# A change to a kernel

A Trainium2 kernel in Tile for eight cores. Each change is traced through the code before it is run; then its result is given, and at the end why.

## The inputs

From the reference program:

~~~python
kernel_name = 'mk_decoder_postln_d1_seqx_r4_13d3c4'
~~~

The reference program's inputs, by name, type and shape, before any split over the cores:

~~~text
x: bfloat16 [4, 1024, 256]
ctx_1024: bfloat16 [4, 154, 256]
L0_attn_A_log: bfloat16 [64]
L0_attn_B: bfloat16 [64, 256]
L0_attn_C: bfloat16 [256, 64]
L0_attn_D: bfloat16 [256]
L0_attn_delta: bfloat16 [256]
L0_attn_gamma: bfloat16 [256]
L0_attn_beta: bfloat16 [256]
L0_attn_freq_align: bfloat16 [256]
L0_attn_reward: bfloat16 [256]
L0_xattn_Wq: bfloat16 [256, 256]
L0_xattn_Wkv: bfloat16 [256, 512]
L0_xattn_Wout: bfloat16 [256, 256]
L0_xattn_bout: bfloat16 [256]
L0_ffn_w1_w: bfloat16 [1024, 256]
L0_ffn_w1_s: bfloat16 [1024]
L0_ffn_w2_w: bfloat16 [1024, 256]
L0_ffn_w2_s: bfloat16 [1024]
L0_ffn_h1_w: bfloat16 [1024, 1024]
L0_ffn_h1_s: bfloat16 [1024]
L0_ffn_h2_w: bfloat16 [1024, 1024]
L0_ffn_h2_s: bfloat16 [1024]
L0_ffn_w3_w: bfloat16 [256, 1024]
L0_ffn_w3_s: bfloat16 [256]
~~~

## The kernel

This version passes the check below. Parts that the changes do not touch are left out, as marked.

~~~python
import numpy as np
import ml_dtypes
import concourse.tile as tile
from concourse import bass, mybir
from concourse.kernels.custom_comms.mesh import (
    tile_mesh_allgather_device,
    tile_mesh_alltoall_device,
)
ACT = mybir.ActivationFunctionType
ALU = mybir.AluOpType
F32 = mybir.dt.float32
BF = mybir.dt.bfloat16
ALL = ("core_a", "core_b", "hbm")
# ... lines 14 to 19 stand in the diff
        "L0_attn_C": (ALL, None),
        "L0_attn_D": (ALL,),
        "L0_attn_freq_align": (ALL,),
        "L0_attn_reward": (ALL,),
        "L0_ffn_w1_w": (ALL, None),
        "L0_ffn_w2_w": (ALL, None),
        "L0_ffn_h1_w": (None, ALL),
        "L0_ffn_h2_w": (None, ALL),
        "L0_ffn_w3_w": (None, ALL),
    }
def kernel(tc, ins, outs):
    nc = tc.nc
    out = outs[0]
    x = ins["x"]
    ctx = ins["ctx_1024"]
    pid = nc.partition_id()
    bidx = pid // 2
    par = pid % 2
    bf16 = ml_dtypes.bfloat16
    k = np.arange(P)[:, None]
# ... lines 40 to 45 stand in the diff
        wp = st.enter_context(tc.sbuf_pool(name="work", bufs=4))
        ps = st.enter_context(tc.psum_pool(name="ps", bufs=2))
        ssm = ExitStack()
        sp_ = ssm.enter_context(tc.sbuf_pool(name="ssm", bufs=1))
        alog = cp.tile([64, 1], BF, name="alog")
        nc.sync.dma_start(out=alog[:], in_=ins["L0_attn_A_log"][:].unsqueeze(1))
        dl0 = cp.tile([64, 1], BF, name="dl0")
        nc.scalar.dma_start(out=dl0[:], in_=ins["L0_attn_delta"][0:1].partition_broadcast(64))
        u = sp_.tile([P, 4, 8, 32], BF, name="u")
        xv = x[:, :, bass.ds(pid * 32, 32)].rearrange("b (c p) d -> p (b c) d", p=P)
        uv = u[:].rearrange("p b c d -> p (b c) d")
        nc.sync.dma_start(out=uv[:, 0:16], in_=xv[:, 0:16])
        nc.gpsimd.dma_start(out=uv[:, 16:32], in_=xv[:, 16:32])
        ctn = cp.tile([32, 65], BF, name="ctn")
        nc.scalar.dma_start(out=ctn[:, 0:64], in_=ins["L0_attn_C"][:, :])
        nc.sync.dma_start(out=ctn[:, 64:65], in_=ins["L0_attn_D"][:].unsqueeze(1))
        fq = cp.tile([32, 1], BF, name="fq")
        nc.scalar.dma_start(out=fq[:], in_=ins["L0_attn_freq_align"][:].unsqueeze(1))
        rw = cp.tile([1, 32], BF, name="rw")
        nc.sync.dma_start(out=rw[:], in_=ins["L0_attn_reward"][:].unsqueeze(0))
        wtmp = cp.tile([1, 1], F32, name="wtmp")
        nc.vector.memset(wtmp[:], 0.0)
        nc.scalar.activation(out=wtmp[:], in_=wtmp[:], func=ACT.Exp)
        expo = sp_.tile([64, 256], F32, name="expo")
        nc.gpsimd.iota(expo[:, 0:128], [[-1, 128]], base=127, channel_multiplier=0, allow_small_or_imprecise_dtypes=True)
        nc.gpsimd.iota(expo[:, 128:256], [[1, 128]], base=1, channel_multiplier=0, allow_small_or_imprecise_dtypes=True)
        ident = cp.tile([P, P], BF, name="ident")
        nc.gpsimd.memset(ident[:], 1.0)
        nc.gpsimd.affine_select(
            out=ident[:], in_=ident[:], pattern=[[-1, P]], compare_op=ALU.is_equal, fill=0.0, base=0, channel_multiplier=1
# ... lines 76 to 79 left out
        e0 = sp_.tile([1, P], BF, name="e0")
        nc.vector.memset(e0[:], 0.0)
        nc.vector.memset(e0[:, 0:1], 1.0)
# ... lines 83 to 86 left out
        gam = cp.tile([P, 256], BF, name="gam")
        nc.scalar.dma_start(out=gam[:], in_=ins["L0_attn_gamma"][:].partition_broadcast(P))
        bet = cp.tile([P, 256], BF, name="bet")
        nc.sync.dma_start(out=bet[:], in_=ins["L0_attn_beta"][:].partition_broadcast(P))
        xb = cp.tile([P, 8, 256], BF, name="xb")
        nc.sync.dma_start(
            out=xb[:],
            in_=x[bass.ds(bidx, 1), :, :].rearrange("o (c p) d -> p (o c) d", p=P),
        )
        w1n = cp.tile([P, 256], BF, name="w1n")
        nc.sync.dma_start(out=w1n[:], in_=ins["L0_ffn_w1_w"][:, :])
        w2n = cp.tile([P, 256], BF, name="w2n")
        nc.sync.dma_start(out=w2n[:], in_=ins["L0_ffn_w2_w"][:, :])
        h1n = cp.tile([P, 8, P], BF, name="h1n")
        nc.sync.dma_start(out=h1n[:], in_=ins["L0_ffn_h1_w"].rearrange("(o p) i -> p o i", p=P))
        h2n = cp.tile([P, 8, P], BF, name="h2n")
        nc.sync.dma_start(out=h2n[:], in_=ins["L0_ffn_h2_w"].rearrange("(o p) i -> p o i", p=P))
        w3n = cp.tile([P, 2, P], BF, name="w3n")
        nc.sync.dma_start(out=w3n[:], in_=ins["L0_ffn_w3_w"].rearrange("(o p) i -> p o i", p=P))
        s3 = cp.tile([P, 256], BF, name="s3")
        nc.sync.dma_start(out=s3[:], in_=ins["L0_ffn_w3_s"][:].partition_broadcast(P))
        wkv = cp.tile([P, 2, 512], BF, name="wkv")
        nc.sync.dma_start(out=wkv[:], in_=ins["L0_xattn_Wkv"].rearrange("(k p) o -> p k o", p=P))
        wq = cp.tile([P, 2, 256], BF, name="wq")
        nc.sync.dma_start(out=wq[:], in_=ins["L0_xattn_Wq"].rearrange("(k p) o -> p k o", p=P))
# ... lines 112 to 117 stand in the diff
        nc.sync.dma_start(out=wo[:], in_=ins["L0_xattn_Wout"].rearrange("(k p) o -> p k o", p=P))
        bo = cp.tile([1, 256], BF, name="bo")
        nc.sync.dma_start(out=bo[:], in_=ins["L0_xattn_bout"][:].unsqueeze(0))
        sc = {}
        for nm in ("w1_s", "w2_s", "h1_s", "h2_s"):
            s = cp.tile([P, 8], BF, name="s" + nm)
            nc.sync.dma_start(out=s[:], in_=ins["L0_ffn_" + nm].rearrange("(o p) -> p o", p=P))
            sc[nm] = s
        la = cp.tile([64, 1], F32, name="la")
        nc.scalar.activation(out=la[:], in_=alog[:], func=ACT.Exp)
        nc.vector.scalar_tensor_tensor(out=la[:], in0=la[:], scalar=-1.0, in1=dl0[:], op0=ALU.mult, op1=ALU.mult)
        nc.scalar.activation(out=rt[0:64, 0:128], in_=expo[:, 0:128], func=ACT.Exp, scale=la[:, 0:1])
        wt = sp_.tile([64, P], BF, name="wt")
        a128 = cp.tile([64, 1], F32, name="a128")
        nc.scalar.activation(out=a128[:], in_=la[:], func=ACT.Exp, scale=128.0)
        nc.scalar.activation(out=wt[:], in_=expo[:, 128:256], func=ACT.Exp, scale=la[:, 0:1])
        nc.vector.tensor_scalar(out=ctn[:], in0=ctn[:], scalar1=fq[:, 0:1], scalar2=None, op0=ALU.mult)
        cps = ps.tile([65, 32], BF, name="cps", tag="mm")
        nc.tensor.transpose(cps[:], ctn[:], ident[0:32, 0:32])
        ctf = cp.tile([65, 32], BF, name="ctf")
        nc.vector.tensor_copy(out=ctf[:], in_=cps[:])
        vps = ps.tile([P, 64], BF, name="vps", tag="mm")
        nc.tensor.transpose(vps[:], rt[0:64, 0:128], ident[0:64, 0:64])
        vw = sp_.tile([P, 64], BF, name="vw")
        nc.vector.tensor_copy(out=vw[:], in_=vps[:])
        sps = ps.tile([64, 2, 512], F32, name="sps", tag="S")
# ... lines 144 to 148 left out
        for b in range(4):
            nc.vector.tensor_copy(out=rrow[:, :, b, 0, :], in_=rw[:].rearrange("o (h d) -> o h d", h=2))
        tt = sp_.tile([P, 32, P], BF, name="tt")
        for g in range(8):
            tp = ps.tile([P, 16, 32], F32, name="tp", tag=("mm", "pv")[g % 2])
            for i in range(16):
                p = g * 16 + i
                nc.tensor.matmul(tp[:, i, :], rt[:, 127 - p : 255 - p], ctf[:], start=True, stop=True)
            dst = tt[:, :, g * 16 : g * 16 + 16].rearrange("q d p -> q p d")
            if g in (2, 4, 6):
                nc.vector.tensor_copy(out=dst, in_=tp[:])
            else:
                nc.scalar.copy(out=dst, in_=tp[:])
        hst = sp_.tile([64, 8, 4, 32], F32, name="hst")
        sv = sps[:].rearrange("n h (b c d) -> n (h b) c d", b=2, c=8)
        for c in range(1, 8):
            if c == 1:
                nc.vector.tensor_copy(out=hst[:, c], in_=sv[:, :, 0, :])
            else:
                nc.vector.scalar_tensor_tensor(
                    out=hst[:, c], in0=hst[:, c - 1], scalar=a128[:, 0:1],
                    in1=sv[:, :, c - 1, :], op0=ALU.mult, op1=ALU.add,
                )
# ... lines 172 to 197 stand in the diff
        tile_mesh_alltoall_device(
            tc, rcv[:].rearrange("p r c d -> p r (c d)"), snd[:].rearrange("p r c d -> p r (c d)"),
            replica_groups=GROUPS,
        )
        ssm.close()
        fp = st.enter_context(tc.sbuf_pool(name="ffn", bufs=2))
        wTa = cp.tile([P, 512], BF, name="wTa")
        wTb = cp.tile([P, 1024], BF, name="wTb")
        wTc = cp.tile([P, 1280], BF, name="wTc")
        tp = ps.tile([P, 4, P], BF, name="wtp", tag="mm")
        for i in range(4):
            nc.tensor.transpose(tp[:, i, :], (w1n, w2n)[i // 2][:, (i % 2) * P : (i % 2) * P + P], ident[:])
        nc.vector.tensor_copy(out=wTa[:], in_=tp[:].rearrange("p a b -> p (a b)"))
        for src, dst in ((h1n, wTb), (h2n, wTc)):
            tp = ps.tile([P, 8, P], BF, name="wtp", tag="mm")
            for i in range(8):
                nc.tensor.transpose(tp[:, i, :], src[:, i, :], ident[:])
            nc.vector.tensor_copy(out=dst[:, 0:1024], in_=tp[:].rearrange("p a b -> p (a b)"))
        tp = ps.tile([P, 2, P], BF, name="wtp", tag="mm")
        for i in range(2):
            nc.tensor.transpose(tp[:, i, :], w3n[:, i, :], ident[:])
        nc.vector.tensor_tensor(out=wTc[:, 1024:1280], in0=tp[:].rearrange("p a b -> p (a b)"), in1=s3[:], op=ALU.mult)
        wAa = cp.tile([P, 8, 512], BF, name="wAa")
        wAb = cp.tile([P, 8, 1024], BF, name="wAb")
        wAc = cp.tile([P, 8, 1280], BF, name="wAc")
        for src, dst in ((wTa, wAa), (wTb, wAb), (wTc, wAc)):
            tile_mesh_allgather_device(tc, dst[:], src[:], "R p f -> S p R f", replica_groups=GROUPS)
        def w_lhsT(nm, kb, o):
            if nm == "w1_w":
                return wAa[:, o, kb * P : kb * P + P]
            if nm == "w2_w":
                return wAa[:, o, 256 + kb * P : 256 + kb * P + P]
            return (wAb if nm == "h1_w" else wAc)[:, kb, o * P : o * P + P]
        s1h = cp.tile([P, 8], F32, name="s1h")
        nc.gpsimd.tensor_scalar(out=s1h[:], in0=sc["w1_s"][:], scalar1=0.5, scalar2=None, op0=ALU.mult)
        s12 = cp.tile([P, 8], F32, name="s12")
        nc.gpsimd.tensor_tensor(out=s12[:], in0=s1h[:], in1=sc["w2_s"][:], op=ALU.mult)
        for nm in ("h1_s", "h2_s"):
            sf = cp.tile([P, 8], F32, name="f" + nm)
            nc.gpsimd.tensor_copy(out=sf[:], in_=sc[nm][:])
            sc[nm] = sf
        nhalf = cp.tile([P, 8], F32, name="nhalf")
        nc.gpsimd.memset(nhalf[:], -0.5)
        ones1 = cp.tile([1, P], BF, name="ones1")
        nc.gpsimd.memset(ones1[:], 1.0)
        zrow = cp.tile([1, 512], BF, name="zrow")
        nc.gpsimd.memset(zrow[:], 0.0)
        def ln_stats(src_list, n, name):
            mv = wp.tile([P, n, 2], F32, name="mv" + name, tag="mv")
            for i, s in enumerate(src_list):
                stt = wp.tile([P, 6], F32, name="st", tag="st")
                nc.vector.bn_stats(out=stt[:], in_=s)
                nc.vector.bn_aggr(out=mv[:, i, :], in_=stt[:])
            rs = wp.tile([P, n], F32, name="rs" + name, tag="rs")
            nc.vector.tensor_scalar(out=rs[:], in0=mv[:, :, 1], scalar1=EPS, scalar2=None, op0=ALU.add)
            nc.gpsimd.tensor_tensor(out=rs[:], in0=rs[:], in1=nhalf[:, 0:n], op=ALU.pow)
            return mv, rs
        def neg_mr(mv, rs, n):
            nm_ = wp.tile([P, n], F32, name="nmr", tag="nmr")
            nc.vector.scalar_tensor_tensor(
# ... lines 258 to 322 stand in the diff
        nc.vector.tensor_copy(out=va[:, 8, :, 0:16], in_=pv0[:].rearrange("p (h d) -> p h d", h=16))
        prv = ps.tile([32, 256], F32, name="prv", tag="mm")
        for kb in range(2):
            nc.tensor.matmul(prv[:], cxT[:, kb, 128:160], wkv[:, kb, 256:512], start=kb == 0, stop=kb == 1)
        rstage = cp.tile([32, 16, 17], BF, name="rstage")
        nc.gpsimd.memset(rstage[:], 0.0)
# ... lines 329 to 362 stand in the diff
            zb.append(cp.tile([P, 2, 512], BF, name=f"pb{i}"))
        lb = []
        for i in range(2):
# ... lines 366 to 383 stand in the diff
        cnt = [0]
        lcnt = [0]
        def attention(H):
            pv = [ps.tile([P, 16, 17], F32, name=f"pv{i}", tag="pv") for i in range(2)]
            for sl in range(2):
# ... lines 389 to 409 stand in the diff
                        pb = lb[lcnt[0] % 2]
                        lcnt[0] += 1
                    else:
# ... lines 413 to 429 stand in the diff
                            func=ACT.Exp, scale=0.25,
                        )
                        for a_, o in ((0, 64), (0, 128), (1, 64)):
                            nc.vector.tensor_tensor(
                                out=pb[:, :, a_, o : o + 64], in0=pb[:, :, a_, o : o + 64], in1=m1, op=ALU.mult
                            )
# ... lines 436 to 442 stand in the diff
                            )
# ... lines 444 to 474 stand in the diff
                nc.vector.reciprocal(out=rc[:], in_=pv[sl][:, :, 16])
                o_ = wp.tile([P, 256], BF, name="o_", tag="o_")
                nc.vector.tensor_tensor(
                    out=o_[:].rearrange("p (h d) -> p h d", h=16), in0=pv[sl][:, :, 0:16],
                    in1=rc[:].unsqueeze(2).to_broadcast([P, 16, 16]), op=ALU.mult,
                )
                otp = ps.tile([P, 2, P], BF, name="otp", tag="mm")
                for kb in range(2):
                    nc.tensor.transpose(otp[:, kb, :], o_[:, kb * P : kb * P + P], ident[:])
                oT = wp.tile([P, 2, P], BF, name="oT", tag="oT")
                nc.vector.tensor_copy(out=oT[:], in_=otp[:])
                pr2 = ps.tile([P, 256], F32, name="pr2", tag="mm")
                nc.tensor.matmul(pr2[:], ones1[:], bo[:], start=True, stop=False)
                for kb in range(2):
                    nc.tensor.matmul(pr2[:], oT[:, kb, :], wo[:, kb, :], start=False, stop=kb == 1)
                for kb in range(2):
                    nc.tensor.matmul(
                        pr2[:, kb * P : kb * P + P], xoT[:, kb, s * P : s * P + P], ident[:],
                        start=False, stop=True, skip_group_check=True,
                    )
                mv, rs = ln_stats([pr2[:]], 1, "c")
                nc.vector.tensor_scalar(
                    out=x2[:, s, :], in0=pr2[:], scalar1=mv[:, 0, 0:1], scalar2=rs[:, 0:1],
                    op0=ALU.subtract, op1=ALU.mult,
                )
                xtp = ps.tile([P, 2, P], BF, name="x2p", tag="mm")
# ... lines 501 to 511 stand in the diff
                            ab[:, wi, :], w_lhsT(nm, kb, o), xs[:, kb, :], start=kb == 0, stop=kb == 1
                        )
                th = fp.tile([P, 256], F32, name="th", tag="th")
                nc.scalar.activation(out=th[:], in_=ab[:, 0, :], func=ACT.Tanh, scale=s1h[:, o : o + 1])
                t1 = fp.tile([P, 256], F32, name="t1", tag="t1")
                nc.vector.scalar_tensor_tensor(
                    out=t1[:], in0=th[:], scalar=1.0, in1=ab[:, 0, :], op0=ALU.add, op1=ALU.mult
                )
# ... lines 520 to 539 stand in the diff
                    )
                fr = fp.tile([P, 256], F32, name="fr", tag="fr")
                nc.vector.tensor_tensor(out=fr[:], in0=pf[:], in1=x2[:, s, :], op=ALU.add)
                mv, rs = ln_stats([fr[:]], 1, "d")
                nc.vector.tensor_scalar(
# ... lines 545 to 563 stand in the diff
~~~

## The check

Each version is built for the chip and then run in the instruction-level simulator with its race detector on. The run must end, and the outputs must be finite and agree with the reference within bounds. A version can fail by a data race, a semaphore race, a deadlock, NaN or inf, wrong values, a read of memory that it has not written, or a refusal by the build. The simulator fills memory that was never written with NaN and refuses most reads of bytes that still belong to an earlier tile. Tile gives a tile its slot at its first write; tiles of one tag take their slots in the order in which the code first writes them, while other ready work may be reordered; a deadlock over slots is found when the kernel is built.

## Change 1, to the kernel above

~~~diff
--- before.py
+++ after.py
@@ -14,6 +14,7 @@
 GROUPS = [list(range(8))]
 P = 128
 EPS = 1e-5
+SAFE = 240.0
 def input_shard_spec():
     return {
         "ctx_1024": (("core_a", "core_b"), None, None),
@@ -40,6 +41,12 @@
     t = np.arange(64)[None, :]
     mask_np = np.stack([(2 * t + r - k >= 0) for r in range(2)], 1).astype(np.float32)
     mask_d = nc.inline_tensor(mask_np.astype(bf16), "mask_c")
+    qtk_np = np.stack([256 * np.arange(4)[None, :] + 2 * k + r for r in range(2)], 1).astype(np.float32)
+    qtk_d = nc.inline_tensor(qtk_np, "qtk_c")
+    k96 = np.arange(96)[:, None]
+    hm_d = nc.inline_tensor((k96 // 16 == np.arange(6)[None, :]).astype(np.float32), "hm_c")
+    hmk_np = np.stack([(6 * g + k96 // 16 == np.arange(16)[None, :]) for g in range(3)], 1).astype(np.float32)
+    hmk_d = nc.inline_tensor(hmk_np.astype(bf16), "hmk_c")
     from contextlib import ExitStack
     with ExitStack() as st:
         cp = st.enter_context(tc.sbuf_pool(name="const", bufs=1))
@@ -112,6 +119,12 @@
         cx = cp.tile([P, 2, 256], BF, name="cx")
         nc.sync.dma_start(out=cx[:, 0, :], in_=ctx[0, 0:128, :])
         nc.sync.dma_start(out=cx[0:26, 1, :], in_=ctx[0, 128:154, :])
+        qtk = cp.tile([P, 4], F32, name="qtk")
+        nc.gpsimd.dma_start(out=qtk[:], in_=qtk_d[:, bass.ds(par, 1), :].rearrange("k o t -> k (o t)"))
+        hmk = cp.tile([96, 3, 16], BF, name="hmk")
+        nc.gpsimd.dma_start(out=hmk[:], in_=hmk_d[:])
+        hm = cp.tile([96, 6], F32, name="hm")
+        nc.gpsimd.dma_start(out=hm[:], in_=hm_d[:])
         mask = cp.tile([P, 64], BF, name="mask")
         nc.sync.dma_start(out=mask[:], in_=mask_d[:, bass.ds(par, 1), :].rearrange("k o t -> k (o t)"))
         wo = cp.tile([P, 2, 256], BF, name="wo")
@@ -172,26 +185,26 @@
             nc.gpsimd.tensor_tensor(
                 out=hc[:, :, c, :], in0=hst[:, c], in1=ctf[0:64].unsqueeze(1).to_broadcast([64, 4, 32]), op=ALU.mult
             )
-        yps = ps.tile([P, 2, 32, 16], F32, name="yps", tag="S")
         snd = sp_.tile([P, 8, 8, 32], BF, name="snd")
+        sw = snd[:].rearrange("p (b r) c d -> p r b c d", r=2)
         for dh in range(2):
+            yps = ps.tile([P, 32, 16], F32, name="yps", tag="S")
             nc.tensor.matmul(
-                yps[:, dh].rearrange("p c d -> p (c d)"), e0[:],
+                yps[:].rearrange("p c d -> p (c d)"), e0[:],
                 rrow[:, dh].rearrange("o b c d -> o (b c d)"), start=True, stop=True,
             )
             for d in range(16):
                 nc.tensor.matmul(
-                    yps[:, dh, :, d], tt[:, dh * 16 + d, :],
+                    yps[:, :, d], tt[:, dh * 16 + d, :],
                     u[:, :, :, dh * 16 + d].rearrange("p b c -> p (b c)"),
                     start=False, stop=True, skip_group_check=True,
                 )
             nc.tensor.matmul(
-                yps[:, dh], wt[:],
+                yps[:], wt[:],
                 hc[:, :, :, dh * 16 : dh * 16 + 16].rearrange("n b c d -> n (b c) d"),
                 start=False, stop=True, skip_group_check=True,
             )
-            yv = yps[:, dh].rearrange("p (b c) d -> p b c d", c=8)
-            sw = snd[:].rearrange("p (b r) c d -> p r b c d", r=2)
+            yv = yps[:].rearrange("p (b c) d -> p b c d", c=8)
             nc.vector.tensor_copy(out=sw[:, 0, :, :, dh * 16 : dh * 16 + 16], in_=yv)
             nc.scalar.copy(out=sw[:, 1, :, :, dh * 16 : dh * 16 + 16], in_=yv)
         rcv = cp.tile([P, 8, 8, 32], BF, name="rcv")
@@ -258,65 +271,40 @@
                 out=nm_[:], in0=mv[:, :, 0], scalar=-1.0, in1=rs[:], op0=ALU.mult, op1=ALU.mult
             )
             return nm_
-        nc.vector.tensor_tensor(
+        nc.gpsimd.tensor_tensor(
             out=xb[:], in0=xb[:], in1=bet[:].unsqueeze(1).to_broadcast([P, 8, 256]), op=ALU.add
         )
-        x1T = cp.tile([P, 2, 1024], BF, name="x1T")
-        xoT = cp.tile([P, 2, 512], BF, name="xoT")
-        for s in range(4):
-            ysrc = [rcv[:, :, 2 * s + i, :] for i in range(2)]
-            mv, rs = ln_stats(ysrc, 2, "a")
-            nmr = neg_mr(mv, rs, 2)
-            z = wp.tile([P, 2, 256], BF, name="z", tag="z")
-            for i in range(2):
-                nc.scalar.activation(
-                    out=z[:, i, :].rearrange("p (r d) -> p r d", r=8), in_=ysrc[i], func=ACT.Identity,
-                    scale=rs[:, i : i + 1], bias=nmr[:, i : i + 1],
-                )
-            nc.vector.tensor_tensor(out=z[:], in0=z[:], in1=gam[:].unsqueeze(1).to_broadcast([P, 2, 256]), op=ALU.mult)
-            nc.vector.tensor_tensor(out=z[:], in0=z[:], in1=xb[:, 2 * s : 2 * s + 2, :], op=ALU.add)
-            mv, rs = ln_stats([z[:, 0, :], z[:, 1, :]], 2, "b")
-            nmr = neg_mr(mv, rs, 2)
-            x1 = wp.tile([P, 2, 256], BF, name="x1", tag="x1")
-            for i in range(2):
-                nc.scalar.activation(
-                    out=x1[:, i, :], in_=z[:, i, :], func=ACT.Identity,
-                    scale=rs[:, i : i + 1], bias=nmr[:, i : i + 1],
-                )
-            tp = ps.tile([P, 2, 256], BF, name="xtp", tag="mm")
-            for i in range(2):
-                for kb in range(2):
-                    nc.tensor.transpose(
-                        tp[:, kb, i * P : (i + 1) * P], x1[:, i, kb * P : (kb + 1) * P], ident[:]
-                    )
-            nc.vector.tensor_copy(out=x1T[:, :, 256 * s : 256 * s + 256], in_=tp[:])
-            nc.vector.tensor_copy(
-                out=xoT[:, :, 128 * s : 128 * s + 128], in_=x1T[:, :, bass.ds(par + 256 * s, 128, step=2)]
-            )
+        RG = [96, 96, 64]
         cxT = cp.tile([P, 2, 160], BF, name="cxT")
         nc.gpsimd.memset(cxT[:], 0.0)
+        kT = cp.tile([97, 3, 1024], BF, name="kT")
+        kcT = cp.tile([97, 3, 160], BF, name="kcT")
+        qT = cp.tile([96, 3, 512], BF, name="qT")
+        qm = cp.tile([97, 16, 512], BF, name="qm")
+        for tl in (kT, kcT):
+            nc.gpsimd.memset(tl[64:96, 2, :], 0.0)
+            nc.gpsimd.memset(tl[96:97, 0:2, :], 1.0)
+            nc.gpsimd.memset(tl[64:65, 2, :], 1.0)
+        nc.gpsimd.memset(qT[64:96, 2, :], 0.0)
+        nc.gpsimd.memset(qm[96:97, 0:12, :], 0.0)
+        nc.gpsimd.memset(qm[64:65, 12:16, :], 0.0)
+        va = cp.tile([P, 9, 16, 17], BF, name="va")
+        nc.gpsimd.memset(va[:, :, :, 16:17], 1.0)
+        vr = cp.tile([P, 4, 4, 17], BF, name="vr")
+        nc.gpsimd.memset(vr[:], 0.0)
+        kx = cp.tile([96, 3, 3], F32, name="kx")
+        qx = cp.tile([96, 3, 2], F32, name="qx")
         tp = ps.tile([P, 2, 160], BF, name="ctp", tag="mm")
         for kb in range(2):
             nc.tensor.transpose(tp[:, kb, 0:128], cx[:, 0, kb * P : kb * P + P], ident[:])
             nc.tensor.transpose(tp[:, kb, 128:154], cx[0:26, 1, kb * P : kb * P + P], ident[0:26, 0:26])
         nc.vector.tensor_copy(out=cxT[:, :, 0:154], in_=tp[:, :, 0:154])
-        kT = cp.tile([P, 2, 1024], BF, name="kT")
-        kcT = cp.tile([P, 2, 160], BF, name="kcT")
-        qT = cp.tile([P, 2, 512], BF, name="qT")
-        hm = cp.tile([P, 8], F32, name="hm")
-        hm_np = (np.arange(P)[:, None] // 16 == np.arange(8)[None, :]).astype(np.float32)
-        hm_d = nc.inline_tensor(hm_np, "hm_c")
-        nc.gpsimd.dma_start(out=hm[:], in_=hm_d[:])
-        qm = cp.tile([P, 2, 8, 512], BF, name="qm")
-        va = cp.tile([P, 9, 16, 17], BF, name="va")
-        nc.gpsimd.memset(va[:, :, :, 16:17], 1.0)
-        vr = cp.tile([P, 4, 4, 17], BF, name="vr")
-        nc.gpsimd.memset(vr[:], 0.0)
-        for g in range(2):
+        for g in range(3):
+            R = RG[g]
             pc = ps.tile([P, 160], F32, name="pc", tag="mm")
             for kb in range(2):
-                nc.tensor.matmul(pc[:], wkv[:, kb, g * P : g * P + P], cxT[:, kb, :], start=kb == 0, stop=kb == 1)
-            nc.vector.tensor_copy(out=kcT[:, g, :], in_=pc[:])
+                nc.tensor.matmul(pc[0:R], wkv[:, kb, g * 96 : g * 96 + R], cxT[:, kb, :], start=kb == 0, stop=kb == 1)
+            nc.scalar.copy(out=kcT[0:R, g, :], in_=pc[0:R])
         pv0 = ps.tile([P, 256], F32, name="pv0", tag="mm")
         for kb in range(2):
             nc.tensor.matmul(pv0[:], cxT[:, kb, 0:128], wkv[:, kb, 256:512], start=kb == 0, stop=kb == 1)
@@ -329,34 +317,117 @@
         nc.gpsimd.memset(rstage[0:26, :, 16:17], 1.0)
         nc.vector.tensor_copy(out=rstage[:, :, 0:16], in_=prv[:].rearrange("p (h d) -> p h d", h=16))
         for i in range(4):
-            nc.gpsimd.dma_start(
+            nc.sync.dma_start(
                 out=vr[32 * i : 32 * i + 32, :, i, :],
                 in_=rstage[:].rearrange("p (g i) e -> p g i e", i=4)[:, :, i, :],
             )
-        for g in range(2):
-            pq = ps.tile([P, 512], F32, name="pq", tag="mm")
-            for kb in range(2):
-                nc.tensor.matmul(pq[:], wq[:, kb, g * P : g * P + P], xoT[:, kb, :], start=kb == 0, stop=kb == 1)
-            nc.vector.tensor_copy(out=qT[:, g, :], in_=pq[:])
-            for h in range(8):
-                nc.vector.tensor_scalar(
-                    out=qm[:, g, h, :], in0=qT[:, g, :], scalar1=hm[:, h : h + 1], scalar2=None, op0=ALU.mult
-                )
-            for nh in range(2):
-                pk = ps.tile([P, 512], F32, name="pk", tag="mm")
+        nc.vector.tensor_reduce(
+            out=kx[:, :, 2], in_=kcT[0:96], axis=mybir.AxisListType.X, op=ALU.max, apply_absolute_value=True
+        )
+        x1T = cp.tile([P, 2, 1024], BF, name="x1T")
+        xoT = cp.tile([P, 2, 512], BF, name="xoT")
+        def scale_rows(dst, src, mv, rs, i):
+            nc.vector.tensor_scalar(
+                out=dst, in0=src, scalar1=mv[:, i, 0:1], scalar2=rs[:, i : i + 1], op0=ALU.subtract, op1=ALU.mult
+            )
+        lnA = []
+        for hh in range(2):
+            ysrc = [rcv[:, :, 4 * hh + i, :] for i in range(4)]
+            lnA.append(ln_stats(ysrc, 4, "a"))
+        z = cp.tile([P, 8, 256], BF, name="z")
+        lnB = []
+        for hh in range(2):
+            mv, rs = lnA[hh]
+            for p2 in range(2):
+                zz = z[:, 4 * hh + 2 * p2 : 4 * hh + 2 * p2 + 2, :]
+                for i in range(2):
+                    c = 4 * hh + 2 * p2 + i
+                    scale_rows(z[:, c, :].rearrange("p (r d) -> p r d", r=8), rcv[:, :, c, :], mv, rs, 2 * p2 + i)
+                nc.vector.tensor_tensor(out=zz, in0=zz, in1=gam[:].unsqueeze(1).to_broadcast([P, 2, 256]), op=ALU.mult)
+                nc.vector.tensor_tensor(
+                    out=zz, in0=zz, in1=xb[:, 4 * hh + 2 * p2 : 4 * hh + 2 * p2 + 2, :], op=ALU.add
+                )
+            lnB.append(ln_stats([z[:, 4 * hh + i, :] for i in range(4)], 4, "b"))
+        for hh in range(2):
+            mv, rs = lnB[hh]
+            for p2 in range(2):
+                s = 2 * hh + p2
+                for i in range(2):
+                    c = 2 * s + i
+                    scale_rows(z[:, c, :], z[:, c, :], mv, rs, 2 * p2 + i)
+                tp = ps.tile([P, 2, 256], BF, name="xtp", tag="mm")
+                for i in range(2):
+                    for kb in range(2):
+                        nc.tensor.transpose(
+                            tp[:, kb, i * P : (i + 1) * P], z[:, 2 * s + i, kb * P : (kb + 1) * P], ident[:]
+                        )
+                nc.scalar.copy(out=x1T[:, :, 256 * s : 256 * s + 256], in_=tp[:])
+                nc.gpsimd.tensor_copy(
+                    out=xoT[:, :, 128 * s : 128 * s + 128], in_=x1T[:, :, bass.ds(par + 256 * s, 128, step=2)]
+                )
+            k0, q0 = 512 * hh, 256 * hh
+            for g in range(3):
+                R = RG[g]
+                pk = ps.tile([P, 512], F32, name="pk", tag="S")
                 for kb in range(2):
                     nc.tensor.matmul(
-                        pk[:], wkv[:, kb, g * P : g * P + P], x1T[:, kb, nh * 512 : nh * 512 + 512],
+                        pk[0:R], wkv[:, kb, g * 96 : g * 96 + R], x1T[:, kb, k0 : k0 + 512],
                         start=kb == 0, stop=kb == 1,
                     )
-                nc.vector.tensor_copy(out=kT[:, g, nh * 512 : nh * 512 + 512], in_=pk[:])
+                nc.scalar.copy(out=kT[0:R, g, k0 : k0 + 512], in_=pk[0:R])
+                pq = ps.tile([P, 256], F32, name="pq", tag="pv")
+                for kb in range(2):
+                    nc.tensor.matmul(
+                        pq[0:R], wq[:, kb, g * 96 : g * 96 + R], xoT[:, kb, q0 : q0 + 256],
+                        start=kb == 0, stop=kb == 1,
+                    )
+                nc.scalar.copy(out=qT[0:R, g, q0 : q0 + 256], in_=pq[0:R])
+            AM = ALU.abs_max
+            t1 = wp.tile([96, 3, 256], BF, name="mx1", tag="mx1", bufs=1)
+            nc.gpsimd.tensor_tensor(
+                out=t1[:], in0=kT[0:96, :, k0 : k0 + 256], in1=kT[0:96, :, k0 + 256 : k0 + 512], op=AM
+            )
+            nc.gpsimd.tensor_tensor(out=t1[:, :, 0:128], in0=t1[:, :, 0:128], in1=t1[:, :, 128:256], op=AM)
+            nc.vector.tensor_reduce(
+                out=kx[:, :, hh], in_=t1[:, :, 0:128], axis=mybir.AxisListType.X, op=ALU.max, apply_absolute_value=True
+            )
+            t2 = wp.tile([96, 3, 128], BF, name="mx2", tag="mx2", bufs=1)
+            nc.gpsimd.tensor_tensor(
+                out=t2[:], in0=qT[0:96, :, q0 : q0 + 128], in1=qT[0:96, :, q0 + 128 : q0 + 256], op=AM
+            )
+            nc.vector.tensor_reduce(
+                out=qx[:, :, hh], in_=t2[:], axis=mybir.AxisListType.X, op=ALU.max, apply_absolute_value=True
+            )
+        kxm = cp.tile([96, 3], F32, name="kxm")
+        nc.vector.tensor_reduce(out=kxm[:], in_=kx[:], axis=mybir.AxisListType.X, op=ALU.max)
+        nc.vector.tensor_scalar(out=kxm[:], in0=kxm[:], scalar1=1e15, scalar2=None, op0=ALU.min)
+        qxm = cp.tile([96, 3], F32, name="qxm")
+        nc.vector.tensor_reduce(out=qxm[:], in_=qx[:], axis=mybir.AxisListType.X, op=ALU.max)
+        prod = cp.tile([96, 3], BF, name="prod")
+        nc.vector.scalar_tensor_tensor(out=prod[:], in0=qxm[:], scalar=1e15, in1=kxm[:], op0=ALU.min, op1=ALU.mult)
+        bp = ps.tile([1, 16], F32, name="bp", tag="mm")
+        for g in range(3):
+            nc.tensor.matmul(bp[:], prod[:, g : g + 1], hmk[:, g, :], start=g == 0, stop=g == 2)
+        bmx = cp.tile([1, 1], F32, name="bmx")
+        nc.vector.tensor_reduce(out=bmx[:], in_=bp[:], axis=mybir.AxisListType.X, op=ALU.max)
+        flag = cp.tile([1, 1], mybir.dt.int32, name="flag")
+        nc.vector.tensor_scalar(out=flag[:], in0=bmx[:], scalar1=SAFE, scalar2=None, op0=ALU.is_gt)
+        for hh in range(2):
+            q0 = 256 * hh
+            for h in range(16):
+                g, R = h // 6, RG[h // 6]
+                eng = nc.gpsimd if h % 4 == 3 else nc.vector
+                eng.tensor_scalar(
+                    out=qm[0:R, h, q0 : q0 + 256], in0=qT[0:R, g, q0 : q0 + 256],
+                    scalar1=hm[0:R, h % 6 : h % 6 + 1], scalar2=None, op0=ALU.mult,
+                )
         for c in range(8):
             pvv = ps.tile([P, 256], F32, name="pvv", tag="mm")
             for kb in range(2):
                 nc.tensor.matmul(
                     pvv[:], x1T[:, kb, c * P : c * P + P], wkv[:, kb, 256:512], start=kb == 0, stop=kb == 1
                 )
-            nc.vector.tensor_copy(out=va[:, c, :, 0:16], in_=pvv[:].rearrange("p (h d) -> p h d", h=16))
+            nc.scalar.copy(out=va[:, c, :, 0:16], in_=pvv[:].rearrange("p (h d) -> p h d", h=16))
         NPB = 3
         zb = []
         for i in range(NPB):
@@ -366,18 +437,58 @@
             z_ = cp.tile([P, 2, 2, 256], BF, name=f"lb{i}")
             nc.gpsimd.memset(z_[:, :, :, 0:64], 0.0)
             lb.append(z_)
+        fv = nc.values_load(flag[0:1, 0:1], min_val=0, max_val=1)
+        with tc.If(fv > 0):
+            kio = fp.tile([P, 1024], F32, name="kio", tag="stg", bufs=1)
+            nc.gpsimd.iota(kio[:], [[1, 1024]], base=0, channel_multiplier=0, allow_small_or_imprecise_dtypes=True)
+            for g in range(3):
+                R = RG[g]
+                with tc.For_i(6 * g, min(6 * g + 6, 16), 1) as hv:
+                    mall = wp.tile([P, 4], F32, name="mall", tag="mall", bufs=1)
+                    for s in range(4):
+                        lq = qm[0:R, bass.ds(hv, 1), s * P : s * P + P].rearrange("p o q -> p (o q)")
+                        sm = ps.tile([P, 2, 512], F32, name="sm", tag="S")
+                        for j in range(2):
+                            nc.tensor.matmul(
+                                sm[:, j, :], lq, kT[0:R, g, 512 * j : 512 * j + 512], start=True, stop=True
+                            )
+                        sx = ps.tile([P, 160], F32, name="sx", tag="mm")
+                        nc.tensor.matmul(sx[:], lq, kcT[0:R, g, :], start=True, stop=True)
+                        mk = fp.tile([P, 1024], F32, name="mk", tag="mk", bufs=1)
+                        nc.vector.tensor_scalar(
+                            out=mk[:], in0=kio[:], scalar1=qtk[:, s : s + 1], scalar2=-1e30, op0=ALU.is_gt, op1=ALU.mult
+                        )
+                        nc.vector.tensor_tensor(
+                            out=mk[:], in0=mk[:], in1=sm[:].rearrange("p a b -> p (a b)"), op=ALU.add
+                        )
+                        m2 = wp.tile([P, 2], F32, name="m2", tag="m2", bufs=2)
+                        nc.vector.tensor_reduce(out=m2[:, 0:1], in_=mk[:], axis=mybir.AxisListType.X, op=ALU.max)
+                        nc.vector.tensor_reduce(
+                            out=m2[:, 1:2], in_=sx[:, 0:154], axis=mybir.AxisListType.X, op=ALU.max
+                        )
+                        nc.vector.tensor_reduce(out=mall[:, s : s + 1], in_=m2[:], axis=mybir.AxisListType.X, op=ALU.max)
+                    mneg = wp.tile([P, 4], BF, name="mneg", tag="mneg", bufs=1)
+                    nc.vector.tensor_scalar(out=mneg[:], in0=mall[:], scalar1=-1.0, scalar2=None, op0=ALU.mult)
+                    mt = ps.tile([1, 512], F32, name="mt", tag="mm")
+                    for s in range(4):
+                        nc.tensor.matmul(mt[:, s * P : s * P + P], mneg[:, s : s + 1], ident[:], start=True, stop=True)
+                    nc.vector.tensor_copy(
+                        out=qm[R : R + 1, bass.ds(hv, 1), :].rearrange("p o q -> p (o q)"), in_=mt[:]
+                    )
         x2 = cp.tile([P, 4, 256], BF, name="x2")
         x2T = cp.tile([P, 2, 512], BF, name="x2T")
         fin = cp.tile([P, 4, 256], BF, name="fin")
         prem = cp.tile([P, 4, 512], BF, name="prem")
-        krem = cp.tile([P, 2, 32], BF, name="krem")
-        nc.vector.tensor_copy(out=krem[:], in_=kcT[:, :, 128:160])
-        for g in range(4):
+        krem = cp.tile([97, 3, 32], BF, name="krem")
+        nc.vector.tensor_copy(out=krem[0:96], in_=kcT[0:96, :, 128:160])
+        nc.vector.tensor_copy(out=krem[96:97, 0:2], in_=kcT[96:97, 0:2, 128:160])
+        def leftover(g):
             sp = ps.tile([P, 512], F32, name="spr", tag="mm")
             for i in range(4):
                 h = 4 * g + i
+                R = RG[h // 6] + 1
                 nc.tensor.matmul(
-                    sp[32 * i : 32 * i + 32, :], krem[:, h // 8, :], qm[:, h // 8, h % 8, :],
+                    sp[32 * i : 32 * i + 32, :], krem[0:R, h // 6, :], qm[0:R, h, :],
                     start=True, stop=True, tile_position=(0, 32 * i),
                 )
             nc.scalar.activation(out=prem[:, g, :], in_=sp[:], func=ACT.Exp, scale=0.25)
@@ -389,21 +500,20 @@
                 nc.tensor.matmul(
                     pv[sl][:].rearrange("p h e -> p (h e)"), zrow[:, 0:128], zrow[:, 0:272], start=True, stop=True
                 )
-                for g in range(4):
-                    nc.tensor.matmul(
-                        pv[sl][:, 4 * g : 4 * g + 4, :].rearrange("p h e -> p (h e)"),
-                        prem[:, g, (2 * H + sl) * P : (2 * H + sl + 1) * P],
-                        vr[:, g].rearrange("p i e -> p (i e)"), start=False, stop=True, skip_group_check=True,
-                    )
             q0 = 256 * H
             nfull = 4 * H
-            blocks = [(8, 0)] + [(c, 0) for c in range(nfull)] + [(nfull, 0)]
+            blocks = [8] + list(range(nfull)) + [nfull]
             pieces = [blocks[i : i + 2] for i in range(0, len(blocks), 2)]
-            def keys(c, gg):
-                return kcT[:, gg, 0:128] if c == 8 else kT[:, gg, c * P : c * P + P]
+            def keys(c, h):
+                R = RG[h // 6] + 1
+                return kcT[0:R, h // 6, 0:128] if c == 8 else kT[0:R, h // 6, c * P : c * P + P]
+            def queries(h, a, b):
+                return qm[0 : RG[h // 6] + 1, h, q0 + a : q0 + b]
+            def acc(sl, h, p_, c):
+                nc.tensor.matmul(pv[sl][:, h, :], p_, va[:, c, h, :], start=False, stop=True, skip_group_check=True)
+            m1 = mask[:].unsqueeze(1).to_broadcast([P, 2, 64])
             for hp in range(8):
                 h0 = 2 * hp
-                gg = h0 // 8
                 for piece in pieces + [None]:
                     sp = ps.tile([P, 2, 512], F32, name="sp", tag="S")
                     if piece is None:
@@ -413,17 +523,19 @@
                         pb = zb[cnt[0] % NPB]
                         cnt[0] += 1
                     for j in range(2):
-                        qh = qm[:, gg, (h0 + j) % 8, q0 : q0 + 256]
+                        h = h0 + j
                         if piece is not None:
-                            for bi, (c, _) in enumerate(piece):
+                            for bi, c in enumerate(piece):
                                 nc.tensor.matmul(
-                                    sp[:, j, 256 * bi : 256 * bi + 256], keys(c, gg), qh, start=True, stop=True
+                                    sp[:, j, 256 * bi : 256 * bi + 256], keys(c, h), queries(h, 0, 256),
+                                    start=True, stop=True,
                                 )
                         else:
-                            nc.tensor.matmul(sp[:, j, 0:64], keys(nfull + 3, gg), qh[:, 192:256], start=True, stop=True)
-                            nc.tensor.matmul(sp[:, j, 64:192], keys(nfull + 2, gg), qh[:, 128:256], start=True, stop=True)
-                            nc.tensor.matmul(sp[:, j, 192:384], keys(nfull + 1, gg), qh[:, 64:256], start=True, stop=True)
-                    m1 = mask[:].unsqueeze(1).to_broadcast([P, 2, 64])
+                            for i, o in ((3, 0), (2, 64), (1, 192)):
+                                nc.tensor.matmul(
+                                    sp[:, j, o : o + 256 - 64 * i], keys(nfull + i, h), queries(h, 64 * i, 256),
+                                    start=True, stop=True,
+                                )
                     if piece is None:
                         nc.scalar.activation(
                             out=pb[:, :, :, 64:256], in_=sp[:, :, 0:384].rearrange("p j (a c) -> p j a c", a=2),
@@ -436,7 +548,7 @@
                     else:
                         n = 256 * len(piece)
                         nc.scalar.activation(out=pb[:, :, 0:n], in_=sp[:, :, 0:n], func=ACT.Exp, scale=0.25)
-                        if piece[-1][0] == nfull:
+                        if piece[-1] == nfull:
                             o = 256 * (len(piece) - 1)
                             nc.vector.tensor_tensor(
                                 out=pb[:, :, o : o + 64], in0=pb[:, :, o : o + 64], in1=m1, op=ALU.mult
@@ -444,31 +556,24 @@
                     for j in range(2):
                         h = h0 + j
                         if piece is not None:
-                            for bi, (c, _) in enumerate(piece):
+                            for bi, c in enumerate(piece):
                                 for sl in range(2):
                                     o = 256 * bi + 128 * sl
-                                    nc.tensor.matmul(
-                                        pv[sl][:, h, :], pb[:, j, o : o + 128], va[:, c, h, :],
-                                        start=False, stop=True, skip_group_check=True,
-                                    )
+                                    acc(sl, h, pb[:, j, o : o + 128], c)
                         else:
-                            nc.tensor.matmul(
-                                pv[1][:, h, :], pb[:, j, 0, 0:128], va[:, nfull + 3, h, :],
-                                start=False, stop=True, skip_group_check=True,
-                            )
-                            nc.tensor.matmul(
-                                pv[1][:, h, :], pb[:, j, 0, 128:256], va[:, nfull + 2, h, :],
-                                start=False, stop=True, skip_group_check=True,
-                            )
-                            nc.tensor.matmul(
-                                pv[0][:, h, :], pb[:, j, 1, 0:128],
-                                va[:, nfull + 1, h, :],
-                                start=False, stop=True, skip_group_check=True,
-                            )
-                            nc.tensor.matmul(
-                                pv[1][:, h, :], pb[:, j, 1, 128:256], va[:, nfull + 1, h, :],
-                                start=False, stop=True, skip_group_check=True,
-                            )
+                            acc(1, h, pb[:, j, 0, 0:128], nfull + 3)
+                            acc(1, h, pb[:, j, 0, 128:256], nfull + 2)
+                            acc(0, h, pb[:, j, 1, 0:128], nfull + 1)
+                            acc(1, h, pb[:, j, 1, 128:256], nfull + 1)
+                    yield
+            for sl in range(2):
+                s = 2 * H + sl
+                for g in range(4):
+                    nc.tensor.matmul(
+                        pv[sl][:, 4 * g : 4 * g + 4, :].rearrange("p h e -> p (h e)"),
+                        prem[:, g, s * P : s * P + P],
+                        vr[:, g].rearrange("p i e -> p (i e)"), start=False, stop=True, skip_group_check=True,
+                    )
             for sl in range(2):
                 s = 2 * H + sl
                 rc = wp.tile([P, 16], F32, name="rc", tag="rc")
@@ -501,11 +606,18 @@
                 for kb in range(2):
                     nc.tensor.transpose(xtp[:, kb, :], x2[:, s, kb * P : kb * P + P], ident[:])
                 nc.vector.tensor_copy(out=x2T[:, :, s * P : s * P + P], in_=xtp[:])
+                yield
+        outv = out.rearrange("b (s p two) d -> s p b (two d)", p=P, two=2)
         def ffn(H):
+            tags = ("mm",) if H == 0 else ("mm", "pv")
+            tc_ = [0]
+            def tag():
+                tc_[0] += 1
+                return tags[tc_[0] % len(tags)]
             xs = x2T[:, :, 256 * H : 256 * H + 256]
             h0 = fp.tile([P, 8, 256], BF, name="h0", tag="h0")
             for o in range(8):
-                ab = ps.tile([P, 2, 256], F32, name="ab", tag="mm")
+                ab = ps.tile([P, 2, 256], F32, name="ab", tag=tag())
                 for wi, nm in enumerate(("w1_w", "w2_w")):
                     for kb in range(2):
                         nc.tensor.matmul(
@@ -520,20 +632,31 @@
                 nc.vector.scalar_tensor_tensor(
                     out=h0[:, o, :], in0=t1[:], scalar=s12[:, o : o + 1], in1=ab[:, 1, :], op0=ALU.mult, op1=ALU.mult
                 )
+                yield
             prev = h0
             for nm, snm in (("h1_w", "h1_s"), ("h2_w", "h2_s")):
-                hn = fp.tile([P, 8, 256], BF, name="h" + nm, tag="h" + nm)
+                hn = fp.tile([P, 8, 256], BF, name="h" + nm, tag="h" + nm, bufs=1)
+                if H == 0:
+                    stg = fp.tile([P, 8, 256], F32, name="stg", tag="stg", bufs=1)
                 for o in range(8):
-                    pp = ps.tile([P, 256], F32, name="pp", tag="mm")
+                    pp = ps.tile([P, 256], F32, name="pp", tag=tag())
                     for kb in range(8):
                         nc.tensor.matmul(
                             pp[:], w_lhsT(nm, kb, o), prev[:, kb, :], start=kb == 0, stop=kb == 7
                         )
-                    nc.scalar.activation(out=hn[:, o, :], in_=pp[:], func=ACT.Gelu, scale=sc[snm][:, o : o + 1])
+                    if H == 0:
+                        nc.vector.tensor_scalar(
+                            out=stg[:, o, :], in0=pp[:], scalar1=sc[snm][:, o : o + 1], scalar2=None, op0=ALU.mult
+                        )
+                    else:
+                        nc.scalar.activation(out=hn[:, o, :], in_=pp[:], func=ACT.Gelu, scale=sc[snm][:, o : o + 1])
+                    yield
+                if H == 0:
+                    nc.scalar.activation(out=hn[:], in_=stg[:], func=ACT.Gelu)
                 prev = hn
             for sl in range(2):
                 s = 2 * H + sl
-                pf = ps.tile([P, 256], F32, name="pf", tag="mm")
+                pf = ps.tile([P, 256], F32, name="pf", tag=tag())
                 for kb in range(8):
                     nc.tensor.matmul(
                         pf[:], prev[:, kb, sl * P : sl * P + P], wAc[:, kb, 1024:1280], start=kb == 0, stop=kb == 7
@@ -545,19 +668,36 @@
                     out=fin[:, s, :], in0=fr[:], scalar1=mv[:, 0, 0:1], scalar2=rs[:, 0:1],
                     op0=ALU.subtract, op1=ALU.mult,
                 )
-        fall = fp.tile([P, 8, 4, 256], BF, name="fall", bufs=1)
-        attention(0)
-        attention(1)
-        ffn(0)
-        ffn(1)
-        tile_mesh_allgather_device(
-            tc, fall[:].rearrange("p r s d -> p r (s d)"), fin[:].rearrange("p s d -> p (s d)"),
-            "R p f -> S p R f", replica_groups=GROUPS,
-        )
-        for b in range(4):
-            for r in range(2):
-                eng = nc.sync if r == 0 else nc.gpsimd
-                eng.dma_start(
-                    out=out[b].rearrange("(s p two) d -> two p s d", p=P, two=2)[r],
-                    in_=fall[:, 2 * b + r],
-                )
+                yield
+        def gather(s):
+            fall = fp.tile([P, 8, 256], BF, name=f"fall{s}", tag="fall", bufs=2)
+            tile_mesh_allgather_device(tc, fall[:], fin[:, s, :], "R p f -> S p R f", replica_groups=GROUPS)
+            fv_ = fall[:].rearrange("p (b r) d -> p b (r d)", r=2)
+            for i, eng in enumerate((nc.sync, nc.scalar)):
+                eng.dma_start(out=outv[s][:, 2 * i : 2 * i + 2], in_=fv_[:, 2 * i : 2 * i + 2])
+        att = attention(0)
+        for i in range(16):
+            next(att)
+            if i in (2, 4, 6, 8):
+                leftover(i // 2 - 1)
+        for _ in att:
+            pass
+        att = attention(1)
+        f0 = ffn(0)
+        for i in range(32):
+            next(att)
+            if i >= 4 and i % 4 != 3:
+                next(f0)
+        for _ in att:
+            next(f0, None)
+        for _ in f0:
+            pass
+        gather(0)
+        gather(1)
+        f1 = ffn(1)
+        for i in range(25):
+            next(f1)
+        gather(2)
+        for _ in f1:
+            pass
+        gather(3)
~~~

### Trace

1. The diff, in order.
- SAFE and the inline tensors `qtk_np` (128,2,4), `hm` (96,6), `hmk` (96,3,16), each with its load.
- The scan output `yps` becomes one tile [P,32,16] per `dh`, tag S.
- Projections regroup from 2x128 to 3 groups of 96, 96, 64 rows, with one extra row in `kT`, `kcT`, `qm`. Layer norms move to four chunks per call. Some PSUM copies move to ScalarE, and pk/pq take tags S/pv.
- A bound on the scores gives `flag`. A `tc.If` holding `For_i` loops fills the extra row of `qm`.
- `attention` and `ffn` become generators, and `leftover` a function called between the steps of attention(0). ffn(0) stages in `stg`, and `hn` gets bufs=1.
- The gather splits into four, with tag fall and bufs=2.

2. Scan PSUM. One `yps` is 32*16*4 = 2048 bytes, exactly one bank. The `e0` matmul with `start=True` writes all 512 columns, so it clears and sets every bit. The 16 strided matmuls and the `wt` matmul then add. `sps` holds one S slot, `yps` for dh=0 takes the other, and dh=1 takes the slot of `sps` after the `hst` reads. `hc`, which dh=0 needs, follows those same reads, so no cycle forms. `sw` is only a hoisted view.

3. PSUM total. Tag S is 2 slots of 2 banks, mm 2 banks, pv 2 banks: 8 banks. pk [P,512] F32 is 2 KiB; sm [P,2,512] is two banks; mt [1,512] is one. All fit.

4. Are all rows of `kT`, `kcT`, `qT`, `qm` written before use? For g=0,1, rows 0..95 come from `pk[0:R]` and row 96 from `memset(tl[96:97, 0:2, :], 1.0)`. For g=2, rows 0..63 are copied, rows 64..95 are zeroed, then row 64 is set to 1. `keys` reads R+1 = 97 or 65 rows, all written. `qm` rows 0:R come from the `tensor_scalar` loop; row 96 for heads 0..11 and row 64 for heads 12..15 are zeroed. Heads 12..15 read 65 rows. `krem[0:96]` takes row 64 of g=2 with it, and row 96 is copied for `0:2` only; group 2 never reads row 96. Closed.

5. Head masks. Head h sits in group h//6 at rows 16*(h%6). `hm` column h%6 picks `k96 // 16`. Head 11: g=1, column 5, rows 80..95, projection columns 96+80 = 176 = 11*16. Head 15: g=2, column 3, rows 48..63, columns 192+48 = 240 = 15*16. Correct. `hmk` for g=2 gives 12+4 = 16 at rows 64 and above, which matches no head, so the ones row stays out of the bound.

6. Layer norms. `mv` and `rs` have bufs=4. The live set is lnA[0], lnA[1], lnB[0], lnB[1], four at most, before later reuse. `nhalf[:, 0:4]` lies in its 8 columns. `(x - mean) * rs` replaces scale and bias with the same value. `scale_rows` on z runs in place with identical patterns, so no partial overlap arises. `xoT` takes columns par+256s, step 2, after the `x1T` copy of that s.

7. Bound. hh=0 folds keys 0..511, hh=1 folds 512..1023, and `kx[:, :, 2]` holds context: all three columns are written before `kxm`. t1 is [96,3,256], cut to 128, then reduced. The queries fold 256 to 128. Whether GpSimd accepts `abs_max` in a tensor_tensor is not stated by the Trainium skill; that remains a small build risk. No operand there lies in PSUM, and both inputs start at partition 0. `bp` contracts 96 rows for 3 groups with `start=g == 0`. `flag` is int32 0 or 1, within min_val and max_val.

8. Does the If matter for values when it is not taken? The extra row is 0, so scores are unchanged. When it is taken, row R receives -max per query for all 512 columns: `mneg` [128,1] times ident gives [1,128] at each s. The ones row of the keys adds it to every score of the head, context leftovers included through `krem`, so the softmax ratio is unchanged. The causal limit `kio > qtk` uses 256s + 2k + par, the token of that query. In mt, each `start=True` clears the bits of the bank, but nothing accumulates afterwards. The dynamic head index is in a free dimension, and the start partitions are 96 or 64.

9. Can slots block around the If? kio takes the only stg slot, and its readers are all within the block; ffn's stg is first written after it. mk, mall and mneg with bufs=1 are consumed before the next first write. sm and sx use S and mm, whose earlier tiles pk and pvv have their ScalarE readers already in program order. Closed.

10. Generator counts. attention(0): blocks [8,0], one piece plus None, 2*8 = 16 yields, matching `range(16)`. Leftovers at i=2,4,6,8 give g=0,1,2,3, before the `prem` matmuls that follow the 16th yield. attention(1): blocks 8,0..4 give 3 pieces plus None, 4*8 = 32. ffn has 8+8+8+2 = 26 yields. During attention(1), i=4..31 without i%4==3 is 28-7 = 21 steps; the tail adds 2, and the loop finishes the rest. No StopIteration can escape. ffn(0) starts after attention(0) has written x2T columns 0..255.

11. pv accumulation. The `zrow` matmul covers 272 columns with start=True; everything later adds. Moving the `prem` products to the end keeps the sums, and the division comes after. The None piece keeps offsets 0, 64, 192 for chunks 3, 2, 1, and its pb slices match the removed lines.

12. Tags during interleaving. ffn(0) uses only mm, and each ab or pp is consumed before its yield. otp, pr2 and x2p are likewise finished within their section. ffn(1) adds pv only after attention(1) is exhausted. `hn` with bufs=1: ffn(1) writes h1 after ffn(0)'s reads. The second `stg` waits for the first Gelu, which depends on nothing later.

13. Gathers. f1's 25th step yields after fin s=2 is written, then gather(2); the last follows fin s=3. `fall` holds 4096 bytes, two slots, so gather(2) reuses gather(0)'s slot after its two output DMAs. Remote writes into a reused slot rest on the collective's ready signals, whose code is left out. The output view p b (two d) pairs with p b (r d): token 256s+2p+r, source core 2b+r. Both halves i=0,1 cover batches 0..3.

14. Space. fall drops 16 to 8 KiB, hn drops 8 KiB, and wp's z and x1 drop 8 KiB. Added are stg 8, mk 4, z 4, kT 2, and small tiles. Growth is near zero.

15. No failing line was met. The riskiest new access is the partition-96 or partition-64 row that the score matmuls read; the memsets on `kT`, `kcT` and `qm` close it on both branches. The residual doubts are builder acceptance of the If with nested loops and of `abs_max` on GpSimd. The forecast is a pass.

Verdict before the run: it passes the check (chance of passing: 80 in 100).

### Result

The version was refused by the build.

~~~text
AssertionError: tensor_tensor on nc.gpsimd: abs_max with in0 dt.bfloat16, in1 dt.bfloat16 and out dt.bfloat16 has no Pool-engine datapath: with a floating-point out the Pool engine runs only pow, or add, subtract and mult on floating-point inputs (neuron-cc: NCC_IBIR766 "the Pool engine only supports pow/add/subtract/mult for float TensorTensor", or NCC_IXCG966 / NCC_IXCG083 when in0 is a 32- or 64-bit integer); use nc.vector.tensor_tensor
~~~

## Trying a fix

Step 7 named this build risk. The message's abs_max with bfloat16 in0, in1 and out is `op=AM` in three `nc.gpsimd.tensor_tensor` folds: two into `t1`, one into `t2`. All three must move to VectorE, as the message directs.

~~~diff
--- before.py
+++ after.py
@@ -385,13 +385,13 @@
             AM = ALU.abs_max
             t1 = wp.tile([96, 3, 256], BF, name="mx1", tag="mx1", bufs=1)
-            nc.gpsimd.tensor_tensor(
+            nc.vector.tensor_tensor(
                 out=t1[:], in0=kT[0:96, :, k0 : k0 + 256], in1=kT[0:96, :, k0 + 256 : k0 + 512], op=AM
             )
-            nc.gpsimd.tensor_tensor(out=t1[:, :, 0:128], in0=t1[:, :, 0:128], in1=t1[:, :, 128:256], op=AM)
+            nc.vector.tensor_tensor(out=t1[:, :, 0:128], in0=t1[:, :, 0:128], in1=t1[:, :, 128:256], op=AM)
             nc.vector.tensor_reduce(
                 out=kx[:, :, hh], in_=t1[:, :, 0:128], axis=mybir.AxisListType.X, op=ALU.max, apply_absolute_value=True
             )
             t2 = wp.tile([96, 3, 128], BF, name="mx2", tag="mx2", bufs=1)
-            nc.gpsimd.tensor_tensor(
+            nc.vector.tensor_tensor(
                 out=t2[:], in0=qT[0:96, :, q0 : q0 + 128], in1=qT[0:96, :, q0 + 128 : q0 + 256], op=AM
             )
~~~

No `abs_max` stays on GpSimd, and the remaining GpSimd tensor_tensor calls use add, mult or pow. The operands lie in SBUF and start at partition 0, so no quadrant mismatch arises. Tiles, slots and space stay as they were, and the in-place fold overlaps its first input exactly. The refusal stopped the build early, so the conditional block, its loops and the four gathers remain untried; that is the main risk. Chance of passing: 72 in 100.

The patched version stopped with an error in the simulator.

~~~text
concourse.bass_interp.WorkerFailure: Worker process crashed during simulation: 1 (exit code 1), 2 (exit code 1), 3 (exit code 1), 4 (exit code 1), 5 (exit code 1), 6 (exit code 1), 7 (exit code 1), 8 (exit code 1)
Worker 1 raised NotImplementedError: DVE TensorTensor wait:S[Activation_88]>=23 out=[dt.bfloat16@mx1_679_set:[[768, 96], [1, 768]]] in=[dt.bfloat16@kT_501_set:[[3072, 96], [1024, 3], [1, 256]], dt.bfloat16@kT_501_set+256:[[3072, 96], [1024, 3], [1, 256]]] op=AluOpType.abs_max  update:S[DVE_88]++1 layer=timed_kernel: abs_max has no VectorE implementation on trn2 (neuron-cc rejects it); use GpSimd
(The other workers' errors are in this exception's `raised`, and on stderr.)
~~~

### A second try, on top of the first

The run shows that the first try removed the GpSimd refusal, but its patch fell short: the engine was not the whole fault. Worker 1 stopped at a DVE TensorTensor with `abs_max`, reading `kT` at offsets 0 and 256 and writing 768 elements on 96 partitions. That is the first fold, `t1` at hh=0. With bfloat16 operands the build refuses this operation on GpSimd, and the simulator has none on VectorE, so no `op=AM` fold can stay; the second into `t1` and the one into `t2` share the fault. The bound needs only the largest magnitude per row. The `tensor_reduce` for `kx[:, :, 2]` already takes it by max with `apply_absolute_value=True`. The two later reductions can do so over all 512 key columns and 256 query columns, with no folds.

~~~diff
--- before.py
+++ after.py
@@ -383,19 +383,11 @@
                     )
                 nc.scalar.copy(out=qT[0:R, g, q0 : q0 + 256], in_=pq[0:R])
-            AM = ALU.abs_max
-            t1 = wp.tile([96, 3, 256], BF, name="mx1", tag="mx1", bufs=1)
-            nc.vector.tensor_tensor(
-                out=t1[:], in0=kT[0:96, :, k0 : k0 + 256], in1=kT[0:96, :, k0 + 256 : k0 + 512], op=AM
-            )
-            nc.vector.tensor_tensor(out=t1[:, :, 0:128], in0=t1[:, :, 0:128], in1=t1[:, :, 128:256], op=AM)
             nc.vector.tensor_reduce(
-                out=kx[:, :, hh], in_=t1[:, :, 0:128], axis=mybir.AxisListType.X, op=ALU.max, apply_absolute_value=True
-            )
-            t2 = wp.tile([96, 3, 128], BF, name="mx2", tag="mx2", bufs=1)
-            nc.vector.tensor_tensor(
-                out=t2[:], in0=qT[0:96, :, q0 : q0 + 128], in1=qT[0:96, :, q0 + 128 : q0 + 256], op=AM
+                out=kx[:, :, hh], in_=kT[0:96, :, k0 : k0 + 512], axis=mybir.AxisListType.X, op=ALU.max,
+                apply_absolute_value=True,
             )
             nc.vector.tensor_reduce(
-                out=qx[:, :, hh], in_=t2[:], axis=mybir.AxisListType.X, op=ALU.max, apply_absolute_value=True
+                out=qx[:, :, hh], in_=qT[0:96, :, q0 : q0 + 256], axis=mybir.AxisListType.X, op=ALU.max,
+                apply_absolute_value=True,
             )
         kxm = cp.tile([96, 3], F32, name="kxm")
~~~

No `abs_max` is left, and both reductions take the form of the `kcT` one. They read rows 0 to 95 of all three groups, which the copies and memsets have written, and give the same maxima as the folds would. Two scratch tiles disappear, so space shrinks slightly. The build got through, so slots and loops are accepted. The remaining risk is a race or a wrong value in the steps the simulator had not reached. Chance of passing: 83 in 100.

The patched version passed the check.

The run confirms that the build and the simulator accept both direct reductions; the patched version was not run on a chip, and no run shows that the `tc.If` arm was taken. The patch cures the fault for the check. It gives up the folds and their GpSimd work. The first try said the folds "must move to VectorE"; the second run refuted that.

## Why change 1 failed

The deciding rule for the first refusal comes from the build's message: with a floating-point output, a Pool tensor_tensor runs only pow, or add, subtract and mult on floating-point inputs. The second run adds the other half: a VectorE tensor_tensor has no absolute maximum on trn2, and neuron-cc rejects one. That message's advice to use GpSimd does not help these `BF` folds, and the first message's advice to use VectorE does not either.

Before the change no printed line used the operation. The bound on the scores, whose folds use it, came in with the change. The bound itself needs only the largest magnitude per row, as the patched version shows.

On a chip. The build refuses this version, so no program exists and nothing reaches a chip.

The trace in hindsight. Step 7 went wrong. It reached the line, called it "a small build risk", and let step 15 forecast a pass. Step 15's "No failing line was met" is false: the three `op=AM` folds are such lines, and step 7 had read them. Its "riskiest new access", the extra row, was not what the build refused. The printed code gave reason for more weight: the other Pool tensor_tensor calls in view use `ALU.mult`, `ALU.add` and `ALU.pow`, so `abs_max` had no precedent there, and it was used three times on `BF` tiles. That pattern raises the suspicion; the rule itself is the message's. The change already held another form for the same quantity: the VectorE `tensor_reduce` with `apply_absolute_value=True`. The patched version turns to it, and the last run accepts it.

Step 9 says the ScalarE readers of pk and pvv precede the If in program order. sm shares S with pk and sx shares mm with pvv, which agrees. In step 14 the removed z and x1 tiles were 4 slots of 1 KiB each, 8 KiB in all, and `qm` is rightly absent from the additions: 2*8*512 and 16*512 are both 8192 elements per partition, so it does not grow.

To carry over. When a change puts an elementwise tensor_tensor with a floating-point output on the Pool engine, check its ALU operation against pow, add, subtract and mult, and for the last three check that the inputs are floating-point too. An operation that no Pool call in the kernel uses should count as a main build risk, and moving it to VectorE is a repair only if that engine has the operation.
